# A change to a kernel

A Trainium2 kernel in raw Bass. Each change is traced through the code before it is run; then its result is given, and at the end why.

## The inputs

From the reference program:

~~~python
kernel_name = 'mk_prb_d1_jaxref_r2_6b548a'
_drawn_inputs = setup_inputs
def setup_inputs(seed: int=0):
    np.random.seed(seed)
    _w = jnp.asarray
    def _L0_attn_setup():
        import jax, jax.numpy as jnp
        import numpy as np
        N, B, C = (144, 64, 512)
        H = 16
        P_PER_TASK = 4
        NUM_TASKS = 7
        def _prompt_mask(n, p, num_tasks, dtype):
            P = (num_tasks + 1) * p
            r = jnp.arange(n)[:, None]
            c = jnp.arange(n)[None, :]
            blocked = (c < P) & ~((r < P) & (r >= c // p * p))
            return jnp.where(blocked, -jnp.inf, 0.0).astype(dtype)
        key = jax.random.key(seed)
        k1, k2, k3 = jax.random.split(key, 3)
        x = jax.random.normal(k1, (N, B, C), dtype=jnp.float32)
        Wqkv = jax.random.normal(k2, (3 * C, C), dtype=jnp.float32) * 0.02
        bqkv = jnp.zeros((3 * C,), dtype=jnp.float32)
        Wproj = jax.random.normal(k3, (C, C), dtype=jnp.float32) * 0.02
        bproj = jnp.zeros((C,), dtype=jnp.float32)
        return {'x': x, 'Wqkv': Wqkv, 'bqkv': bqkv, 'Wproj': Wproj, 'bproj': bproj}
    _L0_attn_in = _L0_attn_setup()
    def _L0_ffn_setup():
        import jax, jax.numpy as jnp
        import numpy as np
        FP8_MAX = 448.0
        SCALE = 1.0
        _FP8_DTYPE = getattr(jnp, 'float8_e4m3fn', jnp.float16)
        def quantize_e4m3(t, scale):
            return jnp.clip(t / scale, -FP8_MAX, FP8_MAX).astype(_FP8_DTYPE)
        key = jax.random.key(seed)
        kx, kw = jax.random.split(key)
        B, N, C, F = (8, 2048, 512, 512)
        x = jax.random.normal(kx, (B, N, C), dtype=jnp.float32)
        weight = jax.random.normal(kw, (F, C), dtype=jnp.float32) * 0.02
        bias = jnp.zeros((F,), dtype=jnp.float32)
        return {'x': x, 'weight': weight, 'bias': bias}
    _L0_ffn_in = _L0_ffn_setup()
    _d = {'L0_attn_x': _L0_attn_in['x'], 'L0_attn_Wqkv': _L0_attn_in['Wqkv'], 'L0_attn_bqkv': _L0_attn_in['bqkv'], 'L0_attn_Wproj': _L0_attn_in['Wproj'], 'L0_attn_bproj': _L0_attn_in['bproj'], 'L0_ffn_weight': _L0_ffn_in['weight'], 'L0_ffn_bias': _L0_ffn_in['bias']}
    _x0 = _d['L0_attn_x']
    _d['L0_attn_x'] = jax.random.normal(jax.random.fold_in(jax.random.key(seed), 1), (8, 2048, 512), dtype=_x0.dtype)
    del _x0
    return _d
def setup_inputs(seed=0):
    import zlib
    import numpy as np
    out = dict(_drawn_inputs(seed))
    spreads = {'L0_attn_bqkv': (0.0, 0.1), 'L0_attn_bproj': (0.0, 0.1), 'L0_ffn_bias': (0.0, 0.1)}
    factors = {}
    for name, (base, spread) in spreads.items():
        noise = np.random.default_rng([zlib.crc32(name.encode()), seed]).standard_normal(out[name].shape)
        drawn = base * np.exp(spread * noise) if base else spread * noise
        out[name] = jnp.asarray(drawn.astype(out[name].dtype))
    for name, factor in factors.items():
        out[name] = (out[name] * factor).astype(out[name].dtype)
    return out
~~~

## The kernel

This version passes the check below. Parts that the changes do not touch are left out, as marked.

~~~python
from contextlib import ExitStack
import concourse.bass as bass
from concourse import mybir
F32 = mybir.dt.float32
F16 = mybir.dt.float16
BF16 = mybir.dt.bfloat16
FP8 = mybir.dt.float8e4
I32 = mybir.dt.int32
ALU = mybir.AluOpType
ACT = mybir.ActivationFunctionType
AX_X = mybir.AxisListType.X
AX_XY = mybir.AxisListType.XY
P = 128
N = 8
B = 2048
C = 512
H = 16
D = C // H
KC = C // P
QKV = 3 * C
EPS = 1e-5
PROMPT = 4
TILES = N * B // P
PAIR = 2 * N
QUAD = 4 * C
UNITS = 12
FP8_MAX = 448.0
CHIP_FP8_MAX = 240.0
L_STATS, L_CENTRE, L_NORM, L_KV, L_Q, L_FIRST, L_QK, L_SHIFT, L_SOFT, L_PV, L_SUM, L_RES, L_SPLIT, L_LIN, L_PROJ = \
    1, 2, 3, 4, 5, 7, 8, 9, 10, 11, 12, 12, 13, 14, 15
XT, OT, PRODS = 4, 2, 4
def units_before(n):
    g, r = n // N, n % N
    return UNITS * g + r + max(0, r - 4)
def keys_of(n):
    return PROMPT if n % N < PROMPT else N
def key_units(n):
    return [(units_before(n) + q, 4 * q) for q in range(1 if n % N < PROMPT else 2)]
def heavy_count(i, n):
    return i * N + (n // N) * 4 + max(0, n % N - 3)
def last_unit(n):
    return units_before(n + 1) - 1
def tile_count(i, n):
    return i * PAIR + (n + 1)
def ring_count(i, n, size):
    return i * (PAIR // size) + n // size + 1
def unit_count(i, u):
    return i * (2 * UNITS) + (u + 1)
def after(eng, sem, count):
    if not isinstance(count, int) or count > 0:
        eng.wait_ge(sem, count)
def live(i, j, lag):
    return not isinstance(i, int) or 0 <= i * PAIR + j - lag < TILES
def at(i, j, first_slot):
    return isinstance(i, int) and (i, j) == (0, first_slot)
def run_slots(eng, slot):
    for j in range(PAIR):
        slot(0, j)
    for i in range(1, TILES // PAIR):
        for j in range(PAIR):
            slot(i, j)
    for j in range(PAIR):
        slot(TILES // PAIR, j)
def attention_and_fp8_linear(nc, x, Wqkv, bqkv, Wproj, bproj, Wffn, bffn, out):
    x_v = x.rearrange("n (i two b) c -> n i two b c", two=2, b=P)
    out_v = out.rearrange("n (i two b) c -> n i two b c", two=2, b=P)
    with ExitStack() as ctx:
        def sb(name, shape, dt):
            return ctx.enter_context(nc.sbuf_tensor(name, shape, dt))
        def bank(name):
            return ctx.enter_context(nc.psum_tensor(name, [P, 512], F32))
        def sem(name):
            return ctx.enter_context(nc.semaphore(name))
        wqkv_hi = sb("wqkv_hi", [P, KC, QKV], F16)
        wqkv_lo = sb("wqkv_lo", [P, KC, QKV], F16)
        wproj_hi = sb("wproj_hi", [P, KC, C], F16)
        wproj_lo = sb("wproj_lo", [P, KC, C], F16)
        wffn_q = sb("wffn_q", [P, KC, C], BF16)
        out_bias_rows = sb("out_bias_rows", [P, C], BF16)
# ... lines 80 to 83 left out
        ones = sb("ones", [P, P], BF16)
# ... lines 85 to 90 left out
        out_scale = sb("out_scale", [P, 1], F32)
# ... lines 92 to 94 left out
        xs = sb("xs", [P, 4, C], F32)
# ... lines 96 to 103 left out
        xT8 = sb("xT8", [P, PAIR, KC // 2, P], F16)
        kv = sb("kv", [P, 2 * 2 * N * C], F32)
        k_all = kv[:, 0:2 * N * C].rearrange("p (g m c) -> p g m c", g=2, m=N)
        v_all = kv[:, 2 * N * C:4 * N * C].rearrange("p (g c m) -> p g c m", g=2, m=N)
        linear16 = sb("linear16", [P, C], F16)
# ... lines 109 to 113 left out
        exps = sb("exps", [P, 4, H, N], F32)
        row_sum = sb("row_sum", [P, H], F32)
        inv_sum = sb("inv_sum", [P, 4, H], F32)
        probs = sb("probs", [P, 2, H, N], F32)
        prod_pv = sb("prod_pv", [P, PRODS, QUAD], F32)
        o_nat = sb("o_nat", [P, 2, C], F32)
        o16 = sb("o16", [P, 2, 2 * C], F16)
        oT = sb("oT", [P, OT, 2 * KC, P], F16)
        projected = sb("projected", [P, C], F32)
        k_ps, v_ps, lin_ps, proj_ps = (bank(n) for n in ("k_ps", "v_ps", "lin_ps", "proj_ps"))
        q_ps = tuple(bank(f"q_ps{k}") for k in range(4))
# ... lines 125 to 175 left out
        res_loaded = [sem(f"res_loaded{k}") for k in range(4)]
# ... lines 177 to 190 left out
        q_summed, k_summed, v_summed, lin_summed = (
            sem(n) for n in ("q_summed", "k_summed", "v_summed", "lin_summed"))
        k_kept, v_kept, lin_rounded = (sem(n) for n in ("k_kept", "v_kept", "lin_rounded"))
        qk_multiplied = sem("qk_multiplied")
# ... lines 195 to 199 left out
        exps_ready = sem("exps_ready")
        sum_ready = sem("sum_ready")
        inv_ready = sem("inv_ready")
        probs_ready = sem("probs_ready")
        pv_multiplied = sem("pv_multiplied")
        pv_summed = sem("pv_summed")
        o_hi_ready = sem("o_hi_ready")
        o_lo_ready = sem("o_lo_ready")
        proj_summed = sem("proj_summed")
        proj_scaled = sem("proj_scaled")
        y_ready = sem("y_ready")
        banks = (lin_ps, proj_ps, k_ps, v_ps, *q_ps)
        N_PARTS = 4 * KC
        def part_bank(w):
            return banks[(KC + w) % len(banks)]
        def part_place(w):
            what, c = w // KC, w % KC
            if what == 3:
                return wproj_hi, wproj_lo, c, 0, 1
            return wqkv_hi, wqkv_lo, c, (C, 2 * C, 0)[what], 0
        block = ctx.enter_context(nc.Block())
        @block.sync
        def _(sp):
# ... lines 223 to 236 left out
            def slot(i, j):
                if live(i, j, 0):
                    n = j
                    after(sp, x_lo_ready, tile_count(i, n - 4))
                    sp.dma_start(xn[:, n % 4, :], x_v[n % N, i, n // N]).then_inc(x_loaded[n % 4], 16)
                if live(i, j, L_RES):
                    n = j - L_RES
                    after(sp, y_stored[n % 4], 16 * (ring_count(i, n, 4) - 1))
                    sp.dma_start(xs[:, n % 4, :],
                                 x_v[n % N, i + n // PAIR, (n // N) % 2]).then_inc(res_loaded[n % 4], 16)
                if at(i, j, L_SPLIT):
                    sp.wait_ge(v_bias_projected, 1)
                if live(i, j, L_SPLIT):
                    n = j - L_SPLIT
                    after(sp, o_lo_ready, tile_count(i, n))
                    sp.sem_inc(o_split_seen, 1)
                    after(sp, proj_summed, tile_count(i, n - OT))
                    sp.sem_inc(oT_free_seen, 1)
                    sp.dma_start_transpose(oT[:, n % OT, :, :], o16[:, n % 2, :]).then_inc(oT_moved[n % OT], 16)
                if live(i, j, L_NORM):
                    n = j - L_NORM
                    after(sp, x_hi_q_ready, tile_count(i, n))
                    sp.sem_inc(x_hi_q_seen, 1)
                    after(sp, lin_summed, tile_count(i, n - 12))
                    sp.sem_inc(xT8_free_seen, 1)
                    sp.dma_start_transpose(xT8[:, n % PAIR, :, :],
                                           x8[:, n % 2, :].bitcast(F16)).then_inc(xT8_moved[n % 2], 16)
                    after(sp, x_lo_ready, tile_count(i, n))
                    sp.sem_inc(x_lo_seen, 1)
                    after(sp, q_summed, tile_count(i, n - XT))
                    sp.sem_inc(xT_free_seen, 1)
                    sp.dma_start_transpose(xT[:, n % XT, :, :], x16[:, n % 2, :]).then_inc(xT_moved[n % XT], 16)
                if live(i, j, L_PROJ):
                    n = j - L_PROJ
                    after(sp, y_ready, tile_count(i, n))
                    sp.dma_start(out_v[n % N, i + n // PAIR, (n // N) % 2],
                                 xs[:, n % 4, :]).then_inc(y_stored[n % 4], 16)
            run_slots(sp, slot)
            for k in range(4):
                sp.wait_ge(y_stored[k], 16 * (TILES // 4))
        @block.gpsimd
        def _(pool):
            nc.gpsimd.memset(ident[:, :], 0.0).then_inc(consts_set, 1)
            pool.wait_ge(consts_set, 1)
            nc.gpsimd.affine_select(out=ident[:, :], in_=ident[:, :], compare_op=ALU.not_equal, fill=1.0,
                                    base=0, pattern=[[-1, P]], channel_multiplier=1).then_inc(ident_ready, 1)
            nc.gpsimd.memset(ones[:, :], 1.0).then_inc(consts_set, 1)
            nc.gpsimd.memset(minus_half[:, :], -0.5).then_inc(consts_set, 1)
            nc.gpsimd.memset(out_bias_rows[:, :], 0.0).then_inc(consts_set, 1)
            pool.wait_ge(amax_parts, 1)
            nc.gpsimd.partition_all_reduce(amax[:, 6:8], amax[:, 4:6], P,
                                           bass.bass_isa.ReduceOp.max).then_inc(amax_ready, 1)
            def split_into_rows(b, rows):
                hi, mid, low = bias_parts
                nc.gpsimd.tensor_copy(hi, b).then_inc(bias_steps, 1)
                pool.wait_ge(bias_steps, 2)
                nc.gpsimd.tensor_tensor(bias_rest, b, hi, ALU.subtract).then_inc(bias_steps, 1)
                pool.wait_ge(bias_steps, 3)
                nc.gpsimd.tensor_copy(mid, bias_rest).then_inc(bias_steps, 1)
                pool.wait_ge(bias_steps, 4)
                nc.gpsimd.tensor_tensor(bias_rest, bias_rest, mid, ALU.subtract).then_inc(bias_steps, 1)
                pool.wait_ge(bias_steps, 5)
                nc.gpsimd.tensor_copy(low, bias_rest).then_inc(bias_steps, 1)
                pool.wait_ge(bias_steps, 6)
                pool.wait_ge(consts_set, 4)
                for k, part in enumerate((hi, mid, low)):
                    nc.gpsimd.tensor_copy(rows[32 * k:32 * k + 1, :], part[32 * k:32 * k + 1, :]).then_inc(bias_rows_ready, 1)
                    pool.wait_ge(bias_rows_ready, k + 1)
            pool.wait_ge(scales_ready, 1)
            pool.wait_ge(bk_loaded, 16)
            nc.gpsimd.tensor_scalar(k_bias[:, :], k_bias[:, :], scale[:, 0:1], 1.0, ALU.mult, ALU.mult).then_inc(k_bias_ready, 1)
            pool.wait_ge(bq_loaded, 16)
            nc.gpsimd.tensor_scalar(q_bias[:, :], q_bias[:, :], scale[:, 0:1], 1.0, ALU.mult, ALU.mult).then_inc(q_bias_ready, 1)
            pool.wait_ge(out_biases_loaded, 32)
            nc.gpsimd.tensor_tensor(bo_all, bo_all, bffn_all, ALU.add).then_inc(bias_steps, 1)
            pool.wait_ge(bias_steps, 1)
            nc.gpsimd.tensor_scalar(bo_all, bo_all, out_unscale[:, 0:1], 1.0, ALU.mult,
                                    ALU.mult).then_inc(out_biases_scaled, 1)
            def products(i, n, u, m0):
                v = v_all[:, (n // N) % 2, :, m0:m0 + 4].rearrange("p (h d) m -> p h d m", d=D)
                p = probs[:, n % 2, :, m0:m0 + 4].unsqueeze(2).broadcast_to([P, H, D, 4])
                o = prod_pv[:, u % PRODS, :].rearrange("p (h d m) -> p h d m", d=D, m=4)
                after(pool, probs_ready, tile_count(i, n))
                after(pool, v_kept, tile_count(i, N * (n // N) + m0 + 3))
                after(pool, pv_summed, unit_count(i, u - PRODS))
                nc.gpsimd.tensor_tensor(o, v, p, ALU.mult).then_inc(pv_multiplied, 1)
            def slot(i, j):
                if at(i, j, L_SOFT):
                    pool.wait_ge(out_bias_summed, 1)
                    split_into_rows(bo_all, out_bias_rows)
                if live(i, j, L_PV):
                    n = j - L_PV
                    keys = keys_of(n)
                    after(pool, inv_ready, tile_count(i, n))
                    after(pool, pv_multiplied, unit_count(i, last_unit(n - 2)))
                    nc.gpsimd.tensor_tensor(probs[:, n % 2, :, 0:keys], exps[:, n % 4, :, 0:keys],
                                            inv_sum[:, n % 4, :].unsqueeze(2).broadcast_to([P, H, keys]),
                                            ALU.mult).then_inc(probs_ready, 1)
                    products(i, n, *key_units(n)[0])
                if live(i, j, L_SHIFT):
                    n = j - L_SHIFT
                    keys = keys_of(n)
                    after(pool, max_ready, tile_count(i, n))
                    after(pool, exps_ready, tile_count(i, n - 2))
                    nc.gpsimd.tensor_tensor(shifted[:, n % 2, :, 0:keys], scores[:, n % 2, :, 0:keys],
                                            row_max[:, n % 2, :].unsqueeze(2).broadcast_to([P, H, keys]),
                                            ALU.subtract).then_inc(shifted_ready, 1)
                if live(i, j, L_SPLIT):
                    n = j - L_SPLIT
                    after(pool, o_hi_ready, tile_count(i, n))
                    nc.gpsimd.tensor_tensor(o16[:, n % 2, C:2 * C], o_nat[:, n % 2, :], o16[:, n % 2, 0:C],
                                            ALU.subtract).then_inc(o_lo_ready, 1)
                if live(i, j, L_CENTRE):
                    n = j - L_CENTRE
                    after(pool, var_ready, tile_count(i, n))
                    after(pool, xn_ready, tile_count(i, n - 2))
                    nc.gpsimd.tensor_tensor(rstd[:, n % 2, :], var_eps[:, :], minus_half[:, :],
                                            ALU.pow).then_inc(rstd_ready, 1)
                if live(i, j, L_NORM):
                    n = j - L_NORM
                    after(pool, x_hi_q_ready, tile_count(i, n))
                    nc.gpsimd.tensor_tensor(x16[:, n % 2, C:2 * C], xn[:, n % 4, :], x16[:, n % 2, 0:C],
                                            ALU.subtract).then_inc(x_lo_ready, 1)
                if live(i, j, L_PV):
                    n = j - L_PV
                    for unit in key_units(n)[1:]:
                        products(i, n, *unit)
                if live(i, j, L_FIRST) and keys_of(j - L_FIRST) == N:
                    n = j - L_FIRST
                    after(pool, q_copied, heavy_count(i, n))
                    after(pool, k_kept, tile_count(i, N * (n // N)))
                    after(pool, qk_reduced, unit_count(i, units_before(n - 1)))
                    nc.gpsimd.tensor_tensor(prod_qk[:, 0, :], q_first[:, :], k_all[:, (n // N) % 2, 0, :],
                                            ALU.mult).then_inc(first_key_multiplied, 1)
                if live(i, j, L_PROJ):
                    n = j - L_PROJ
                    after(pool, proj_scaled, tile_count(i, n))
                    after(pool, res_loaded[n % 4], 16 * ring_count(i, n, 4))
                    nc.gpsimd.tensor_tensor(xs[:, n % 4, :], xs[:, n % 4, :], projected[:, :],
                                            ALU.add).then_inc(y_ready, 1)
            run_slots(pool, slot)
        @block.scalar
        def _(act):
            act.wait_ge(ident_ready, 1)
            for a, factor in enumerate((1.0, 2.0, -2.0)):
                nc.scalar.activation(diagonals[:, a, :], ident[:, :], ACT.Copy, scale=factor).then_inc(diagonals_ready, 1)
            act.wait_ge(wffn_clipped, 1)
            nc.scalar.activation(q_small, clipped, ACT.Copy, saturate=False).then_inc(small_ready, 1)
            nc.scalar.activation(q_half_small, clipped, ACT.Copy, scale=0.5, saturate=False).then_inc(small_ready, 1)
            for c in range(KC):
                act.wait_ge(wffn_transposed, c + 1)
                nc.scalar.activation(wffn_q[:, c, :], banks[c][:, :], ACT.Copy).then_inc(wffn_ready, 1)
            act.wait_ge(scales_ready, 1)
            def high_parts(first, last):
                for w in range(first, last):
                    hi, _, c, col, which = part_place(w)
                    act.wait_ge(w_transposed, w + 1)
                    nc.scalar.activation(hi[:, c, col:col + 512], part_bank(w)[:, :], ACT.Copy,
                                         scale=scale[:, which:which + 1]).then_inc(w_hi_ready, 1)
            high_parts(0, 2 * KC)
            def preset_q(i, n):
                after(act, qk_multiplied, unit_count(i, last_unit(n - 4)))
                nc.scalar.activation(q_ps[n % 4][:, :], q_bias[:, :], ACT.Copy).then_inc(q_preset, 1)
            def slot(i, j):
# ... lines 401 to 430 left out
                if live(i, j, L_SPLIT):
# ... lines 432 to 434 left out
                    after(act, oT_moved[(n - 2) % OT], 16 * ring_count(i, n - 2, OT))
                    nc.scalar.activation(o16[:, n % 2, 0:C], o_nat[:, n % 2, :], ACT.Copy).then_inc(o_hi_ready, 1)
                if live(i, j, L_NORM):
                    n = j - L_NORM
# ... lines 439 to 447 left out
                if live(i, j, L_NORM):
                    n = j - L_NORM
                    after(act, xn_ready, tile_count(i, n))
                    after(act, xT_moved[(n - 2) % XT], 16 * ring_count(i, n - 2, XT))
                    after(act, xT8_moved[n % 2], 16 * (ring_count(i, n, 2) - 1))
                    nc.scalar.activation(x16[:, n % 2, 0:C], xn[:, n % 4, :], ACT.Copy)
                    nc.scalar.activation(x8[:, n % 2, :], xn[:, n % 4, :], ACT.Copy,
                                         saturate=False).then_inc(x_hi_q_ready, 1)
                if live(i, j, L_PROJ):
                    n = j - L_PROJ
                    after(act, proj_summed, tile_count(i, n))
                    after(act, y_ready, tile_count(i, n - 1))
                    nc.scalar.activation(projected[:, :], proj_ps[:, :], ACT.Copy,
                                         scale=out_scale[:, 0:1]).then_inc(proj_scaled, 1)
                if live(i, j, L_LIN):
                    n = j - L_LIN
                    after(act, lin_summed, tile_count(i, n))
                    after(act, proj_preset, tile_count(i, n - 1))
                    nc.scalar.activation(linear16[:, :], lin_ps[:, :], ACT.Copy).then_inc(lin_rounded, 1)
                    if at(i, j, L_LIN):
                        act.wait_ge(out_bias_summed, 1)
                    after(act, lin_rounded, tile_count(i, n))
                    after(act, proj_scaled, tile_count(i, n - 1))
                    nc.scalar.activation(proj_ps[:, :], linear16[:, :], ACT.Copy,
                                         scale=out_unscale[:, 0:1]).then_inc(proj_preset, 1)
                if live(i, j, L_KV):
                    n = j - L_KV
                    g = n // N
                    after(act, k_summed, tile_count(i, n))
                    after(act, qk_multiplied, unit_count(i, UNITS * (g - 1) - 1))
                    nc.scalar.activation(k_all[:, g % 2, n % N, :], k_ps[:, :], ACT.Copy).then_inc(k_kept, 1)
                if live(i, j, L_KV) and live(i, j + 1, L_KV):
                    after(act, k_kept, tile_count(i, j - L_KV))
                    nc.scalar.activation(k_ps[:, :], k_bias[:, :], ACT.Copy).then_inc(k_preset, 1)
                if live(i, j, L_KV):
                    n = j - L_KV
                    g = n // N
                    after(act, v_summed, tile_count(i, n))
                    after(act, pv_multiplied, unit_count(i, UNITS * (g - 1) - 1))
                    nc.scalar.activation(v_all[:, g % 2, :, n % N], v_ps[:, :], ACT.Copy).then_inc(v_kept, 1)
            run_slots(act, slot)
        @block.tensor
        def _(pe):
# ... lines 491 to 501 left out
            for w in range(N_PARTS):
# ... lines 503 to 509 left out
                for o in range(4):
                    nat = wproj_nat[:, o, :] if which else wqkv_nat[:, col // P + o, :]
                    last = nc.tensor.transpose(part_bank(w)[:, o * P:(o + 1) * P], nat[:, c * P:(c + 1) * P],
                                               ident[:, :])
                last.then_inc(w_transposed, 1)
            def split_products(acc, t, w_hi, w_lo, col, first=True):
                parts = [(c, w, c) for c in range(KC) for w in (w_hi, w_lo)] + [(KC + c, w_hi, c) for c in range(KC)]
                for k, (tc, w, c) in enumerate(parts):
                    last = nc.tensor.matmul(acc[:, :], t[:, tc, :], w[:, c, col:col + 512],
                                            start=first and k == 0, stop=k == len(parts) - 1,
                                            skip_group_check=not first)
                return last
            def wait_for_lin(i, j):
                if live(i, j, L_LIN):
                    n = j - L_LIN
                    after(pe, xT8_moved[n % 2], 16 * ring_count(i, n, 2))
                    after(pe, lin_rounded, tile_count(i, n - 1))
            def slot(i, j):
                if at(i, j, L_KV):
                    pe.wait_ge(w_ready, N_PARTS)
                    for b in (k_ps, *q_ps):
                        last = nc.tensor.matmul(b[:, :], wqkv_hi[:, 0, 0:P], wqkv_hi[:, 0, 0:512], start=True, stop=True)
                    last.then_inc(banks_opened, 1)
                if at(i, j, L_KV + 1):
                    pe.wait_ge(v_bias_split, 1)
                    split_products(proj_ps, oT[:, 0, :, :], wproj_hi, wproj_lo, 0).then_inc(v_bias_projected, 1)
                if at(i, j, L_PROJ):
                    pe.wait_ge(bias_rows_ready, 3)
                if live(i, j, L_PROJ):
                    n = j - L_PROJ
                    after(pe, oT_moved[n % OT], 16 * ring_count(i, n, OT))
                    after(pe, proj_preset, tile_count(i, n))
                    wait_for_lin(i, j)
                    nc.tensor.matmul(proj_ps[:, :], ones[:, :], out_bias_rows[:, :], start=False, stop=False,
                                     skip_group_check=True)
                    split_products(proj_ps, oT[:, n % OT, :, :], wproj_hi, wproj_lo, 0, first=False).then_inc(proj_summed, 1)
                if live(i, j, L_LIN) and not live(i, j, L_PROJ):
                    wait_for_lin(i, j)
                if live(i, j, L_LIN):
                    n = j - L_LIN
                    x8_pairs = xT8[:, n % PAIR, :, :].bitcast(FP8).rearrange("p j (t e) -> p j t e", e=2)
                    for c in range(KC):
                        last = nc.tensor.matmul(lin_ps[:, :], x8_pairs[:, c // 2, :, c % 2], wffn_q[:, c, :],
                                                start=c == 0, stop=c == KC - 1)
                    last.then_inc(lin_summed, 1)
                if live(i, j, L_KV):
                    n = j - L_KV
                    t = xT[:, n % XT, :, :]
                    after(pe, xT_moved[n % XT], 16 * ring_count(i, n, XT))
                    after(pe, k_preset, tile_count(i, n))
                    split_products(k_ps, t, wqkv_hi, wqkv_lo, C, first=False).then_inc(k_summed, 1)
                    after(pe, v_kept, tile_count(i, n - 1))
                    split_products(v_ps, t, wqkv_hi, wqkv_lo, 2 * C).then_inc(v_summed, 1)
                if live(i, j, L_Q):
                    n = j - L_Q
                    after(pe, q_preset, tile_count(i, n))
                    split_products(q_ps[n % 4], xT[:, n % XT, :, :], wqkv_hi, wqkv_lo, 0,
                                   first=False).then_inc(q_summed, 1)
            run_slots(pe, slot)
        @block.vector
        def _(dve):
            dve.wait_ge(wffn_loaded, 16)
            nc.vector.tensor_scalar(clipped, wffn_nat, CHIP_FP8_MAX, -CHIP_FP8_MAX, ALU.min,
                                    ALU.max).then_inc(wffn_clipped, 1)
            nc.vector.tensor_scalar(half_w, wffn_nat, 0.5, FP8_MAX / 2, ALU.mult, ALU.min).then_inc(wffn_halved, 1)
            dve.wait_ge(wffn_halved, 1)
            nc.vector.tensor_scalar(q_half, half_w, -FP8_MAX / 2, None, ALU.max, saturate=False).then_inc(q_half_ready, 1)
# ... lines 577 to 606 left out
            def low_parts(first, last):
                for w in range(first, last):
                    hi, lo, c, col, which = part_place(w)
                    dve.wait_ge(w_hi_ready, w + 1)
                    nc.vector.scalar_tensor_tensor(out=lo[:, c, col:col + 512], in0=part_bank(w)[:, :],
                                                   scalar=scale[:, which:which + 1], in1=hi[:, c, col:col + 512],
                                                   op0=ALU.mult, op1=ALU.subtract).then_inc(w_ready, 1)
            low_parts(0, KC)
            def scores_of_unit(i, n, u, m0):
                after(dve, q_summed, tile_count(i, n))
                after(dve, k_kept, tile_count(i, N * (n // N) + m0 + 3))
                after(dve, qk_reduced, unit_count(i, u - 1))
                shared = keys_of(n) == N and m0 == 0
                row, m1 = (0, m0 + 1) if shared else (1, m0)
                k = k_all[:, (n // N) % 2, m1:m0 + 4, :]
                qb = q_ps[n % 4][:, :].unsqueeze(1).broadcast_to([P, m0 + 4 - m1, C])
                nc.vector.tensor_tensor(prod_qk[:, 1:1 + m0 + 4 - m1, :], qb, k, ALU.mult).then_inc(qk_multiplied, 1)
                after(dve, qk_multiplied, unit_count(i, u))
                if shared:
                    after(dve, first_key_multiplied, heavy_count(i, n))
                after(dve, shifted_ready, tile_count(i, n - 2))
                nc.vector.tensor_reduce(scores[:, n % 2, :, m0:m0 + 4].rearrange("p h m -> p m h"),
                                        prod_qk[:, row:row + 4, :].rearrange("p m (h d) -> p m h d", d=D), AX_X,
                                        ALU.add).then_inc(qk_reduced, 1)
            def slot(i, j):
                if at(i, j, L_NORM):
                    low_parts(KC, N_PARTS)
                if at(i, j, L_KV):
                    dve.wait_ge(v_bias_loaded, 16)
                    v_bias = v_bias_col[:, :].unsqueeze(2).broadcast_to([P, KC, P])
                    dve.wait_ge(scales_ready, 1)
                    nc.vector.tensor_scalar(oT[:, 0, 0:KC, :], v_bias, scale[:, 0:1], None, ALU.mult).then_inc(scale_steps, 1)
                    dve.wait_ge(scale_steps, 7)
                    nc.vector.scalar_tensor_tensor(out=oT[:, 0, KC:2 * KC, :], in0=v_bias,
                                                   scalar=scale[:, 0:1], in1=oT[:, 0, 0:KC, :],
                                                   op0=ALU.mult, op1=ALU.subtract).then_inc(v_bias_split, 1)
                if at(i, j, L_KV + 1):
                    dve.wait_ge(v_bias_projected, 1)
                    dve.wait_ge(out_biases_scaled, 1)
                    nc.vector.tensor_tensor(bo_all, proj_ps[:, :], bo_all, ALU.add).then_inc(out_bias_summed, 1)
                if live(i, j, L_STATS):
                    n = j - L_STATS
                    after(dve, x_loaded[n % 4], 16 * ring_count(i, n, 4))
                    after(dve, mean_var_ready, tile_count(i, n - 1))
                    nc.vector.bn_stats(stats[:, :], xn[:, n % 4, :]).then_inc(stats_ready, 1)
                    after(dve, minus_mean_ready, tile_count(i, n - 2))
                    after(dve, stats_ready, tile_count(i, n))
                if live(i, j, L_SUM):
                    n = j - L_SUM
                    units = len(key_units(n))
                    place = units_before(n) % PRODS
                    after(dve, pv_multiplied, unit_count(i, last_unit(n)))
                    after(dve, o_lo_ready, tile_count(i, n - 2))
                    nc.vector.tensor_reduce(o_nat[:, n % 2, :],
                                            prod_pv[:, place:place + units, :].rearrange("p q (c m) -> p c q m", m=4),
                                            AX_XY, ALU.add).then_inc(pv_summed, units)
                if live(i, j, L_STATS):
                    n = j - L_STATS
                    nc.vector.bn_aggr(mean_var[:, n % 2, :], stats[:, :]).then_inc(mean_var_ready, 1)
                if live(i, j, L_QK):
                    n = j - L_QK
                    scores_of_unit(i, n, *key_units(n)[0])
                if live(i, j, L_SOFT):
                    n = j - L_SOFT
                    keys = keys_of(n)
                    after(dve, exps_ready, tile_count(i, n))
                    after(dve, inv_ready, tile_count(i, n - 1))
                    nc.vector.tensor_reduce(row_sum[:, :], exps[:, n % 4, :, 0:keys], AX_X, ALU.add).then_inc(sum_ready, 1)
                    after(dve, sum_ready, tile_count(i, n))
                    after(dve, probs_ready, tile_count(i, n - 4))
                    nc.vector.reciprocal(inv_sum[:, n % 4, :], row_sum[:, :]).then_inc(inv_ready, 1)
                if live(i, j, L_QK):
                    n = j - L_QK
                    keys = keys_of(n)
                    for u, m0 in key_units(n)[1:]:
                        scores_of_unit(i, n, u, m0)
                    after(dve, qk_reduced, unit_count(i, last_unit(n)))
                    nc.vector.tensor_reduce(row_max[:, n % 2, :], scores[:, n % 2, :, 0:keys], AX_X,
                                            ALU.max).then_inc(max_ready, 1)
            run_slots(dve, slot)
_INS = ['L0_attn_x', 'L0_attn_Wqkv', 'L0_attn_bqkv', 'L0_attn_Wproj', 'L0_attn_bproj', 'L0_ffn_weight', 'L0_ffn_bias']
def kernel(**inputs):
    import numpy as np
    import concourse.bacc as bacc
    from concourse.bass_utils import run_bass_kernel_spmd
    nc = bacc.Bacc("TRN2", target_bir_lowering=False, num_devices=1)
    arrays, args = {}, []
    for name in _INS:
        a = np.ascontiguousarray(inputs[name])
        arrays[f"in_{name}"] = a
        args.append(nc.dram_tensor(f"in_{name}", a.shape, mybir.dt.from_np(a.dtype), kind="ExternalInput").ap())
    shape = inputs['L0_attn_x'].shape
    args.append(nc.dram_tensor("out", shape, F32, kind="ExternalOutput").ap())
    attention_and_fp8_linear(nc, *args)
    r = run_bass_kernel_spmd(nc, [arrays], core_ids=[0])
    return r.results[0]["out"]
~~~

## The check

Each version is built for the chip and then run in the instruction-level simulator with its race detector on. The run must end, and the outputs must be finite and agree with the reference within bounds. A version can fail by a data race, a semaphore race, a deadlock, NaN or inf, wrong values, a read of memory that it has not written, or a refusal by the build. The simulator fills memory that was never written with NaN and refuses most reads of bytes that still belong to an earlier tile.

## Change 1, to the kernel above

~~~diff
--- before.py
+++ after.py
@@ -49,6 +49,9 @@
 def after(eng, sem, count):
     if not isinstance(count, int) or count > 0:
         eng.wait_ge(sem, count)
+LATE_SUM, LATE_PV = TILES - 5, TILES - 2
+def tile(i, n):
+    return i * PAIR + n
 def live(i, j, lag):
     return not isinstance(i, int) or 0 <= i * PAIR + j - lag < TILES
 def at(i, j, first_slot):
@@ -208,6 +211,10 @@
         proj_summed = sem("proj_summed")
         proj_scaled = sem("proj_scaled")
         y_ready = sem("y_ready")
+        late_pv_multiplied, late_o_lo_ready, late_y_ready = (
+            sem(n) for n in ("late_pv_multiplied", "late_o_lo_ready", "late_y_ready"))
+        def proj_bank(t):
+            return q_ps[0] if t >= LATE_SUM and t % 2 else proj_ps
         banks = (lin_ps, proj_ps, k_ps, v_ps, *q_ps)
         N_PARTS = 4 * KC
         def part_bank(w):
@@ -248,7 +255,10 @@
                     sp.wait_ge(v_bias_projected, 1)
                 if live(i, j, L_SPLIT):
                     n = j - L_SPLIT
-                    after(sp, o_lo_ready, tile_count(i, n))
+                    if tile(i, n) >= LATE_PV:
+                        sp.wait_ge(late_o_lo_ready, tile(i, n) - LATE_PV + 1)
+                    else:
+                        after(sp, o_lo_ready, tile_count(i, n))
                     sp.sem_inc(o_split_seen, 1)
                     after(sp, proj_summed, tile_count(i, n - OT))
                     sp.sem_inc(oT_free_seen, 1)
@@ -268,7 +278,10 @@
                     sp.dma_start_transpose(xT[:, n % XT, :, :], x16[:, n % 2, :]).then_inc(xT_moved[n % XT], 16)
                 if live(i, j, L_PROJ):
                     n = j - L_PROJ
-                    after(sp, y_ready, tile_count(i, n))
+                    if tile(i, n) >= LATE_SUM:
+                        sp.wait_ge(late_y_ready, tile(i, n) - LATE_SUM + 1)
+                    else:
+                        after(sp, y_ready, tile_count(i, n))
                     sp.dma_start(out_v[n % N, i + n // PAIR, (n // N) % 2],
                                  xs[:, n % 4, :]).then_inc(y_stored[n % 4], 16)
             run_slots(sp, slot)
@@ -312,6 +325,17 @@
             pool.wait_ge(bias_steps, 1)
             nc.gpsimd.tensor_scalar(bo_all, bo_all, out_unscale[:, 0:1], 1.0, ALU.mult,
                                     ALU.mult).then_inc(out_biases_scaled, 1)
+            def probabilities(i, n):
+                keys = keys_of(n)
+                after(pool, inv_ready, tile_count(i, n))
+                after(pool, pv_multiplied, unit_count(i, last_unit(n - 2)))
+                nc.gpsimd.tensor_tensor(probs[:, n % 2, :, 0:keys], exps[:, n % 4, :, 0:keys],
+                                        inv_sum[:, n % 4, :].unsqueeze(2).broadcast_to([P, H, keys]),
+                                        ALU.mult).then_inc(probs_ready, 1)
+            def low_half_of_o(i, n):
+                after(pool, o_hi_ready, tile_count(i, n))
+                nc.gpsimd.tensor_tensor(o16[:, n % 2, C:2 * C], o_nat[:, n % 2, :], o16[:, n % 2, 0:C],
+                                        ALU.subtract).then_inc(o_lo_ready, 1)
             def products(i, n, u, m0):
                 v = v_all[:, (n // N) % 2, :, m0:m0 + 4].rearrange("p (h d) m -> p h d m", d=D)
                 p = probs[:, n % 2, :, m0:m0 + 4].unsqueeze(2).broadcast_to([P, H, D, 4])
@@ -324,14 +348,14 @@
                 if at(i, j, L_SOFT):
                     pool.wait_ge(out_bias_summed, 1)
                     split_into_rows(bo_all, out_bias_rows)
+                if live(i, j, L_SPLIT) and tile(i, j - L_SPLIT) == LATE_SUM:
+                    low_half_of_o(i, j - L_SPLIT)
                 if live(i, j, L_PV):
                     n = j - L_PV
-                    keys = keys_of(n)
-                    after(pool, inv_ready, tile_count(i, n))
-                    after(pool, pv_multiplied, unit_count(i, last_unit(n - 2)))
-                    nc.gpsimd.tensor_tensor(probs[:, n % 2, :, 0:keys], exps[:, n % 4, :, 0:keys],
-                                            inv_sum[:, n % 4, :].unsqueeze(2).broadcast_to([P, H, keys]),
-                                            ALU.mult).then_inc(probs_ready, 1)
+                    if tile(i, n) < TILES - 1:
+                        probabilities(i, n)
+                    if tile(i, n) == LATE_PV:
+                        probabilities(i, n + 1)
                     products(i, n, *key_units(n)[0])
                 if live(i, j, L_SHIFT):
                     n = j - L_SHIFT
@@ -341,11 +365,8 @@
                     nc.gpsimd.tensor_tensor(shifted[:, n % 2, :, 0:keys], scores[:, n % 2, :, 0:keys],
                                             row_max[:, n % 2, :].unsqueeze(2).broadcast_to([P, H, keys]),
                                             ALU.subtract).then_inc(shifted_ready, 1)
-                if live(i, j, L_SPLIT):
-                    n = j - L_SPLIT
-                    after(pool, o_hi_ready, tile_count(i, n))
-                    nc.gpsimd.tensor_tensor(o16[:, n % 2, C:2 * C], o_nat[:, n % 2, :], o16[:, n % 2, 0:C],
-                                            ALU.subtract).then_inc(o_lo_ready, 1)
+                if live(i, j, L_SPLIT) and tile(i, j - L_SPLIT) < LATE_PV and tile(i, j - L_SPLIT) != LATE_SUM:
+                    low_half_of_o(i, j - L_SPLIT)
                 if live(i, j, L_CENTRE):
                     n = j - L_CENTRE
                     after(pool, var_ready, tile_count(i, n))
@@ -357,7 +378,7 @@
                     after(pool, x_hi_q_ready, tile_count(i, n))
                     nc.gpsimd.tensor_tensor(x16[:, n % 2, C:2 * C], xn[:, n % 4, :], x16[:, n % 2, 0:C],
                                             ALU.subtract).then_inc(x_lo_ready, 1)
-                if live(i, j, L_PV):
+                if live(i, j, L_PV) and tile(i, j - L_PV) < LATE_PV:
                     n = j - L_PV
                     for unit in key_units(n)[1:]:
                         products(i, n, *unit)
@@ -368,7 +389,7 @@
                     after(pool, qk_reduced, unit_count(i, units_before(n - 1)))
                     nc.gpsimd.tensor_tensor(prod_qk[:, 0, :], q_first[:, :], k_all[:, (n // N) % 2, 0, :],
                                             ALU.mult).then_inc(first_key_multiplied, 1)
-                if live(i, j, L_PROJ):
+                if live(i, j, L_PROJ) and tile(i, j - L_PROJ) < LATE_SUM:
                     n = j - L_PROJ
                     after(pool, proj_scaled, tile_count(i, n))
                     after(pool, res_loaded[n % 4], 16 * ring_count(i, n, 4))
@@ -453,7 +474,7 @@
                     nc.scalar.activation(x16[:, n % 2, 0:C], xn[:, n % 4, :], ACT.Copy)
                     nc.scalar.activation(x8[:, n % 2, :], xn[:, n % 4, :], ACT.Copy,
                                          saturate=False).then_inc(x_hi_q_ready, 1)
-                if live(i, j, L_PROJ):
+                if live(i, j, L_PROJ) and tile(i, j - L_PROJ) < LATE_SUM:
                     n = j - L_PROJ
                     after(act, proj_summed, tile_count(i, n))
                     after(act, y_ready, tile_count(i, n - 1))
@@ -467,8 +488,13 @@
                     if at(i, j, L_LIN):
                         act.wait_ge(out_bias_summed, 1)
                     after(act, lin_rounded, tile_count(i, n))
-                    after(act, proj_scaled, tile_count(i, n - 1))
-                    nc.scalar.activation(proj_ps[:, :], linear16[:, :], ACT.Copy,
+                    if tile(i, n) > LATE_SUM + 1:
+                        act.wait_ge(late_y_ready, tile(i, n) - LATE_SUM - 1)
+                    elif tile(i, n) == LATE_SUM:
+                        act.wait_ge(qk_multiplied, unit_count(i, last_unit(n + 1)))
+                    else:
+                        after(act, proj_scaled, min(tile_count(i, n - 1), LATE_SUM))
+                    nc.scalar.activation(proj_bank(tile(i, n))[:, :], linear16[:, :], ACT.Copy,
                                          scale=out_unscale[:, 0:1]).then_inc(proj_preset, 1)
                 if live(i, j, L_KV):
                     n = j - L_KV
@@ -524,6 +550,16 @@
                     n = j - L_LIN
                     after(pe, xT8_moved[n % 2], 16 * ring_count(i, n, 2))
                     after(pe, lin_rounded, tile_count(i, n - 1))
+            def linear(i, j):
+                if live(i, j, L_LIN):
+                    n = j - L_LIN
+                    if live(i, j, L_PROJ) and tile(i, j - L_PROJ) >= LATE_SUM:
+                        wait_for_lin(i, j)
+                    x8_pairs = xT8[:, n % PAIR, :, :].bitcast(FP8).rearrange("p j (t e) -> p j t e", e=2)
+                    for c in range(KC):
+                        last_one = nc.tensor.matmul(lin_ps[:, :], x8_pairs[:, c // 2, :, c % 2], wffn_q[:, c, :],
+                                                    start=c == 0, stop=c == KC - 1)
+                    last_one.then_inc(lin_summed, 1)
             def slot(i, j):
                 if at(i, j, L_KV):
                     pe.wait_ge(w_ready, N_PARTS)
@@ -535,23 +571,23 @@
                     split_products(proj_ps, oT[:, 0, :, :], wproj_hi, wproj_lo, 0).then_inc(v_bias_projected, 1)
                 if at(i, j, L_PROJ):
                     pe.wait_ge(bias_rows_ready, 3)
+                late = live(i, j, L_PROJ) and tile(i, j - L_PROJ) >= LATE_SUM
+                if late:
+                    linear(i, j)
                 if live(i, j, L_PROJ):
                     n = j - L_PROJ
+                    acc = proj_bank(tile(i, n))
                     after(pe, oT_moved[n % OT], 16 * ring_count(i, n, OT))
                     after(pe, proj_preset, tile_count(i, n))
-                    wait_for_lin(i, j)
-                    nc.tensor.matmul(proj_ps[:, :], ones[:, :], out_bias_rows[:, :], start=False, stop=False,
+                    if not late:
+                        wait_for_lin(i, j)
+                    nc.tensor.matmul(acc[:, :], ones[:, :], out_bias_rows[:, :], start=False, stop=False,
                                      skip_group_check=True)
-                    split_products(proj_ps, oT[:, n % OT, :, :], wproj_hi, wproj_lo, 0, first=False).then_inc(proj_summed, 1)
+                    split_products(acc, oT[:, n % OT, :, :], wproj_hi, wproj_lo, 0, first=False).then_inc(proj_summed, 1)
                 if live(i, j, L_LIN) and not live(i, j, L_PROJ):
                     wait_for_lin(i, j)
-                if live(i, j, L_LIN):
-                    n = j - L_LIN
-                    x8_pairs = xT8[:, n % PAIR, :, :].bitcast(FP8).rearrange("p j (t e) -> p j t e", e=2)
-                    for c in range(KC):
-                        last = nc.tensor.matmul(lin_ps[:, :], x8_pairs[:, c // 2, :, c % 2], wffn_q[:, c, :],
-                                                start=c == 0, stop=c == KC - 1)
-                    last.then_inc(lin_summed, 1)
+                if not late:
+                    linear(i, j)
                 if live(i, j, L_KV):
                     n = j - L_KV
                     t = xT[:, n % XT, :, :]
@@ -628,6 +664,32 @@
                 nc.vector.tensor_reduce(scores[:, n % 2, :, m0:m0 + 4].rearrange("p h m -> p m h"),
                                         prod_qk[:, row:row + 4, :].rearrange("p m (h d) -> p m h d", d=D), AX_X,
                                         ALU.add).then_inc(qk_reduced, 1)
+            def softmax_sum(i, n):
+                keys = keys_of(n)
+                after(dve, exps_ready, tile_count(i, n))
+                after(dve, inv_ready, tile_count(i, n - 1))
+                nc.vector.tensor_reduce(row_sum[:, :], exps[:, n % 4, :, 0:keys], AX_X, ALU.add).then_inc(sum_ready, 1)
+                after(dve, sum_ready, tile_count(i, n))
+                after(dve, probs_ready, tile_count(i, n - 4))
+                nc.vector.reciprocal(inv_sum[:, n % 4, :], row_sum[:, :]).then_inc(inv_ready, 1)
+            def late_products(i, n):
+                u, m0 = key_units(n)[1]
+                v = v_all[:, (n // N) % 2, :, m0:m0 + 4].rearrange("p (h d) m -> p h d m", d=D)
+                p = probs[:, n % 2, :, m0:m0 + 4].unsqueeze(2).broadcast_to([P, H, D, 4])
+                o = prod_pv[:, u % PRODS, :].rearrange("p (h d m) -> p h d m", d=D, m=4)
+                dve.wait_ge(probs_ready, tile_count(i, n))
+                dve.wait_ge(v_kept, tile_count(i, N * (n // N) + m0 + 3))
+                dve.wait_ge(pv_summed, unit_count(i, u - PRODS))
+                nc.vector.tensor_tensor(o, v, p, ALU.mult).then_inc(late_pv_multiplied, 1)
+            def late_low_half_of_o(i, n):
+                dve.wait_ge(o_hi_ready, tile_count(i, n))
+                nc.vector.tensor_tensor(o16[:, n % 2, C:2 * C], o_nat[:, n % 2, :], o16[:, n % 2, 0:C],
+                                        ALU.subtract).then_inc(late_o_lo_ready, 1)
+            def late_sum(i, n):
+                dve.wait_ge(proj_summed, tile_count(i, n))
+                dve.wait_ge(res_loaded[n % 4], 16 * ring_count(i, n, 4))
+                nc.vector.scalar_tensor_tensor(out=xs[:, n % 4, :], in0=proj_bank(tile(i, n))[:, :], scalar=out_scale[:, 0:1],
+                                               in1=xs[:, n % 4, :], op0=ALU.mult, op1=ALU.add).then_inc(late_y_ready, 1)
             def slot(i, j):
                 if at(i, j, L_NORM):
                     low_parts(KC, N_PARTS)
@@ -651,12 +713,27 @@
                     nc.vector.bn_stats(stats[:, :], xn[:, n % 4, :]).then_inc(stats_ready, 1)
                     after(dve, minus_mean_ready, tile_count(i, n - 2))
                     after(dve, stats_ready, tile_count(i, n))
+                if live(i, j, L_SUM) and tile(i, j - L_SUM) in (LATE_PV - 2, LATE_PV - 1):
+                    softmax_sum(i, j - L_SUM + 2)
+                if live(i, j, L_SUM) and tile(i, j - L_SUM) == LATE_PV:
+                    late_sum(i, j - L_SUM - 3)
+                    late_products(i, j - L_SUM)
+                    late_products(i, j - L_SUM + 1)
+                if live(i, j, L_SUM) and tile(i, j - L_SUM) == LATE_PV + 1:
+                    late_sum(i, j - L_SUM - 3)
+                    late_low_half_of_o(i, j - L_SUM - 1)
                 if live(i, j, L_SUM):
                     n = j - L_SUM
                     units = len(key_units(n))
                     place = units_before(n) % PRODS
-                    after(dve, pv_multiplied, unit_count(i, last_unit(n)))
-                    after(dve, o_lo_ready, tile_count(i, n - 2))
+                    if tile(i, n) >= LATE_PV:
+                        late = tile(i, n) - LATE_PV
+                        dve.wait_ge(pv_multiplied, TILES // PAIR * 2 * UNITS - 3 + late)
+                        dve.wait_ge(late_pv_multiplied, late + 1)
+                    else:
+                        after(dve, pv_multiplied, unit_count(i, last_unit(n)))
+                    if tile(i, n) < TILES - 1:
+                        after(dve, o_lo_ready, tile_count(i, n - 2))
                     nc.vector.tensor_reduce(o_nat[:, n % 2, :],
                                             prod_pv[:, place:place + units, :].rearrange("p q (c m) -> p c q m", m=4),
                                             AX_XY, ALU.add).then_inc(pv_summed, units)
@@ -666,15 +743,8 @@
                 if live(i, j, L_QK):
                     n = j - L_QK
                     scores_of_unit(i, n, *key_units(n)[0])
-                if live(i, j, L_SOFT):
-                    n = j - L_SOFT
-                    keys = keys_of(n)
-                    after(dve, exps_ready, tile_count(i, n))
-                    after(dve, inv_ready, tile_count(i, n - 1))
-                    nc.vector.tensor_reduce(row_sum[:, :], exps[:, n % 4, :, 0:keys], AX_X, ALU.add).then_inc(sum_ready, 1)
-                    after(dve, sum_ready, tile_count(i, n))
-                    after(dve, probs_ready, tile_count(i, n - 4))
-                    nc.vector.reciprocal(inv_sum[:, n % 4, :], row_sum[:, :]).then_inc(inv_ready, 1)
+                if live(i, j, L_SOFT) and tile(i, j - L_SOFT) < LATE_PV:
+                    softmax_sum(i, j - L_SOFT)
                 if live(i, j, L_QK):
                     n = j - L_QK
                     keys = keys_of(n)
@@ -683,6 +753,11 @@
                     after(dve, qk_reduced, unit_count(i, last_unit(n)))
                     nc.vector.tensor_reduce(row_max[:, n % 2, :], scores[:, n % 2, :, 0:keys], AX_X,
                                             ALU.max).then_inc(max_ready, 1)
+                if live(i, j, L_SUM) and tile(i, j - L_SUM) == TILES - 1:
+                    n = j - L_SUM
+                    late_low_half_of_o(i, n)
+                    for t in range(n - 2, n + 1):
+                        late_sum(i, t)
             run_slots(dve, slot)
 _INS = ['L0_attn_x', 'L0_attn_Wqkv', 'L0_attn_bqkv', 'L0_attn_Wproj', 'L0_attn_bproj', 'L0_ffn_weight', 'L0_ffn_bias']
 def kernel(**inputs):
~~~

### Trace

1. The hunks in order.
- Constants: `LATE_SUM, LATE_PV`, with TILES = 128, are 123 and 126; `tile(i, n)` = 16i + n.
- Three new semaphores. `proj_bank` selects `q_ps[0]` for tiles 123, 125 and 127, and `proj_ps` otherwise.
- SP: the `o16` transposes of tiles 126 and 127 wait on `late_o_lo_ready`; the stores of tiles 123 to 127 wait on `late_y_ready`.
- Pool: `probabilities` and `low_half_of_o` become helpers. Tile 123's low half moves earlier in its slot, and tile 127's probabilities move into tile 126's slot. The second products of 126 and 127, the low halves of 126 and 127, and the sums of 123 to 127 leave Pool.
- ACT: scaling into `projected` stops at tile 122; presets use `proj_bank` with new waits.
- PE: in late slots `linear` comes before the projection, and the accumulator is `proj_bank`.
- DVE: helpers for softmax, late products, late low half and late sum; `L_SUM` gets new waits and loses one for tile 127.

2. Slot numbers, written s = 16i + j. Tile 126 has `L_PV` at s = 137, `L_SUM` at 138, `L_SPLIT` at 139, `L_LIN` at 140 and `L_PROJ` at 141. At s = 138, i = 8 and j = 10, so n = -2. `units_before(-2)` = -12 + 6 + 2 = -4, and `unit_count(8, -4)` = 189. Modulo 4, -4 gives place 0, the same as unit 20. Negative n stays consistent.

3. Do the product counts meet? After tile 125 Pool has made 188 increments. First units of 126 and 127 bring 189 and 190. DVE waits for `TILES // PAIR * 2 * UNITS - 3 + late`, which is 189 then 190, plus `late_pv_multiplied` 1 then 2. The counts match.

4. Are the product rings free? Late unit 21 of tile 126 waits for `pv_summed` 186, which tile 124's sum reached. Unit 23 waits for 188, reached by tile 125's sum at s = 137. Pool's unit 22 waits for 187. The `probs` pair: tile 127 writes `probs[:, 1]` after `pv_multiplied` 188, when tile 125's readers are finished. DVE waits for `probs_ready` and for `v_kept` 128. Closed.

5. Does early `probabilities(i, n + 1)` deadlock? At s = 137 Pool needs `inv_ready` 128. DVE issues `softmax_sum` for tile 127 at s = 137, before its `L_SUM`. It needs `exps_ready` 128, whose `shifted` input Pool made at s = 136. The ACT lines for exps are left out; nothing printed puts a Pool instruction of s = 137 before them.

6. Tile 123's preset goes into `q_ps[0]`. Is Q of tile 124 still needed there? ACT waits for `qk_multiplied` at `unit_count(i, last_unit(n + 1))`: tile 124's last unit, 186. Tile 124 is the last with n % 4 == 0. The copy into `q_first` precedes `first_key_multiplied`, which DVE waits for before reducing unit 16, before its second multiplication. The bank is free.

7. Will PE accumulate in `q_ps[0]`? It was opened by a full 128 × 512 matmul with `start=True`, and later Q groups use `start=False`. The Trainium skill's PSUM page says ACT writes neither set nor clear the bits, so the bits remain set and the preset is added to.

8. Bank reuse. The tile 124 preset waits for `proj_scaled` min(124, 123) = 123, the last ACT read of `proj_ps`. Tiles 125, 126 and 127 wait for `late_y_ready` 1, 2 and 3, the DVE reads of tiles 123, 124 and 125. Each matches the last user of that bank.

9. Does the PE order hold? At s = 138 `linear` handles tile 124 after `lin_rounded` 124, from ACT at s = 137. Projection 123 follows, with `proj_preset` 124. ACT at s = 138 then gets `lin_summed` 125. DVE `late_sum` of 123 gets `proj_summed` 124. At s = 142 there is no `L_LIN` tile, so only the projection is issued. No cycle appears.

10. The tail on DVE. At s = 139: `late_sum` 124, low half 126 after `o_hi_ready` 127, the sum of 127, low half 127 after `o_hi_ready` 128, then late sums 125 to 127. Preset 127 needs `late_y_ready` 3, from tile 125's sum, issued before tile 127's. The transpose of tile 127 needs `late_o_lo_ready` 2, issued before those sums. SP loads residual 127 after store 123, which needs only `late_y_ready` 1. No deadlock.

11. Are the new operands legal? `late_sum` reads one PSUM tensor and one SBUF tensor, with `out_scale` as a [P, 1] scalar, all from partition 0. Late products read two SBUF tensors from the same quadrant. Both are legal. The writer of `out_scale` is in left-out lines; ACT already uses it, but its ordering towards DVE is not visible.

12. `o_nat` reuse. The lines are:
`if tile(i, n) < TILES - 1:`
`    after(dve, o_lo_ready, tile_count(i, n - 2))`
For tile 126 DVE waits for `o_lo_ready` 125, Pool's read of tile 124 in `o_nat[:, 0]`. For tile 127 the wait is skipped. Tile 127 writes `o_nat[:, 1]`, which holds tile 125. Who still reads tile 125 there? ACT's high half (`o_hi_ready` 126) and Pool's `low_half_of_o`, since tile 125 < `LATE_PV` keeps that on Pool at s = 138 (`o_lo_ready` 126).

13. Is Pool's read ordered in another way? The candidates:
- `pv_multiplied` 190: Pool issues unit 22 before the low half of tile 125 in the same slot, so this count says nothing about the later instruction.
- `probs_ready` 128: from s = 137, earlier still.
- `o_hi_ready` 127, waited for in `late_low_half_of_o` of tile 126: it orders ACT's reads, 125 included. The printed ACT wait is `oT_moved[(n - 2) % OT]`, tile 124, whose transpose followed only `o_lo_ready` 125.
- `proj_summed` 125: needs `oT_moved` of tile 124 and preset 125, neither following the low half of tile 125.
- `res_loaded[0]` for tile 124: SP issued it at s = 136.
- `late_pv_multiplied` 2: DVE's own.

14. SP does wait for `o_lo_ready` 126 at s = 138, and then raises `o_split_seen` to 126. Its printed successors are `oT_moved` of 125, the store of 123 and the residual load of 127. DVE waits for none of them before the sum of 127. ACT's `L_SPLIT` lines are partly left out, so an unseen wait there on a count for n - 1 cannot be excluded; freeing `o16[:, n % 2]` calls only for n - 2.

15. The access pair is therefore: Pool reads `o_nat[:, 1, :]` for tile 125, while DVE's `tensor_reduce` writes the same bytes for tile 127. They run on separate engines and share no printed wait. In time the Pool read will probably finish first, because DVE waits on a projection and a high half, so values may well be correct. That is timing and gives no semaphore order.

16. The remaining place is `o16`. DVE's low half of tile 126 is ordered behind the transpose of 124 through `o_hi_ready` 127, and that of tile 127 behind the transpose of 125 through `o_hi_ready` 128. The second wait would also cover Pool's read of tile 125, but it stands after the `o_nat` write, too late.

17. Weighing. Counts, banks and the deadlock paths close. The one open item is the skipped `o_lo_ready` wait for tile 127, an unordered read and write of `o_nat[:, 1, :]` that a race detector should report. Wrong values are less likely than that report. The forecast is a data race, with some room for an ordering in the left-out ACT lines.

Verdict before the run: it fails with a data race (chance of passing: 17 in 100).

### Result

The version failed with a data race.

~~~text
RaceCondition: Single-core race (core 0)
WRITE(o_nat) without proper synchronization with prior op READ(o_nat) which is Pool instruction #1040, but this WRITE is only synchronized with Pool instructions through #1039.
Prior Instruction I-5803 :  PL TensorTensor wait:S[o_hi_ready]>=126 out=[dt.float16@o16_set+1536:[[2048, 128], [1, 512]]] in=[dt.float32@o_nat_set+512:[[1024, 128], [1, 512]], dt.float16@o16_set+1024:[[2048, 128], [1, 512]]] op=AluOpType.subtract  update:S[o_lo_ready]++1
Current Instruction I-22847 : DVE TensorReduce out=[dt.float32@o_nat_set+512:[[1024, 128], [1, 512]]] in=[dt.float32@prod_pv_set+4096:[[8192, 128], [4, 512], [2048, 2], [1, 4]]] op=AluOpType.add axis=AxisListType.XY  update:S[pv_summed]+=2
~~~

## Trying a fix

Step 12 found it: I-5803 is Pool's tile 125 subtract, waiting for `o_hi_ready` 126; I-22847 is DVE's tile 127 reduction into `o_nat[:, 1, :]`. Pool is ordered through #1039, not #1040. Removing the added guard restores `o_lo_ready` 126 before the write.

~~~diff
--- before.py
+++ after.py
@@ -733,6 +733,5 @@
                     else:
                         after(dve, pv_multiplied, unit_count(i, last_unit(n)))
-                    if tile(i, n) < TILES - 1:
-                        after(dve, o_lo_ready, tile_count(i, n - 2))
+                    after(dve, o_lo_ready, tile_count(i, n - 2))
                     nc.vector.tensor_reduce(o_nat[:, n % 2, :],
                                             prod_pv[:, place:place + units, :].rearrange("p q (c m) -> p c q m", m=4),
~~~

Tile 127 has i = 8 and n = -1, so the wait asks for 126, the last count Pool raises, for tile 125. Pool's subtract in slot 138 needs tile 125's high half, which depends on no DVE work of slot 139, so no printed cycle arises. The remaining risk is a second race in the moved tail work, or an ordering that rests on left-out ACT lines. Passing is likely. Chance of passing: 89 in 100.

The patched version passed the check.

The run confirms that the restored wait ends the reported race and that no second fault shows in the simulator; the patched version was not run on a chip. The patch cures the fault. It gives up only the freedom of tile 127's sum to start before Pool's last low half is done, and the rest of the change stays.

## Why change 1 failed

The deciding rule comes from the Trainium skill's architecture page: engines run in parallel and are ordered only by semaphores, so an overwrite before the read is a real hazard on a chip. Whether the timing there would show it was not run. Before the change the same wait stood without a condition and protected every reuse of the two halves.

The trace in hindsight. The forecast was right. Steps 12 and 13 decided it: the skipped wait, then each other wait DVE meets in slot 139, with the product count seen to end one Pool instruction short. Step 15 named the exact pair.

The result settles step 14's doubt: no wait in the left-out ACT `L_SPLIT` lines orders Pool's read before this write. The patched version's pass settles step 5's open exps lines and step 11's unseen `out_scale` ordering as far as the simulator goes. Step 15's remark that the Pool read will probably finish first is a guess and was not run.

To carry over. When a change drops a wait that guards the reuse of a buffer, find the earlier readers on other engines and check that some wait remaining before the write is ordered after those reads, directly or through other waits. A wait met by the instruction just before it in the same queue does not cover it.
